# A change to a kernel

A Trainium2 kernel in raw Bass. Each change is traced through the code before it is run; then its result is given, and at the end why.

## The inputs

From the reference program:

~~~python
kernel_name = 'mk_early_fusion_d1_tok_img768_r4_749f57'
~~~

The reference program's inputs, by name, type and shape:

~~~text
x: float32 [64, 3, 224, 224]
txt: float32 [64, 32, 192]
L0_tok_proj_w: float32 [192, 3840]
L0_tok_proj_b: float32 [192]
L0_tok_gamma: float32 [192]
L0_tok_beta: float32 [192]
L0_attn_Wq: float32 [192, 192]
L0_attn_Wkv: float32 [384, 192]
L0_attn_Wproj: float32 [192, 192]
L0_ffn_w1: float32 [192, 96]
L0_ffn_b1: float32 [96]
L0_ffn_w2: float32 [96, 8]
L0_ffn_b2: float32 [8]
L0_ffn_down_w: float32 [8, 192, 256]
L0_ffn_down_b: float32 [8, 256]
L0_ffn_up_w: float32 [8, 256, 192]
L0_ffn_gamma: float32 [192]
L0_ffn_beta: float32 [192]
~~~

## The kernel

This version passes the check below. Parts that the changes do not touch are left out, as marked.

~~~python
import math
from contextlib import ExitStack
from concourse import bass, mybir
ALU = mybir.AluOpType
ACT = mybir.ActivationFunctionType
AX = mybir.AxisListType
F32 = mybir.dt.float32
F32R = mybir.dt.float32r
I32 = mybir.dt.int32
U32 = mybir.dt.uint32
ds = bass.ds
P = 128
# ... lines 13 to 28 left out
EXPERTS, DFF = 8, 256
# ... lines 30 to 34 left out
TILE = 512
def at_least(eng, sem, count):
    if not isinstance(count, int) or count > 0:
        eng.wait_ge(sem, count)
class Image:
    def __init__(self, jj, k, B):
        self.n = 8 * jj + k
        self.half = 4 * jj + k // 2
        self.quarter = 2 * jj + k // 4
        self.eighth = jj + k // 8
        self.par, self.quad, self.oct = k % 2, k % 4, k % 8
        self.pair = (k % 8) // 2
        self.live = not isinstance(self.n, int) or 0 <= self.n < B
# ... lines 48 to 58 left out
def region_rows(B):
    return B * N + TILE
def tile_count(B):
    return -(-((2 * B * N + EXPERTS * (TILE - 1)) // TILE) // 4) * 4
def stage_attention(nc, B, x_k, txt, w_center, w_halo, tok_b, tok_g, tok_beta, wqk, wv, wproj,
                    w1, b1, w2, b2, beta, tri_d, rank_d, token_d, ident_d, aug_d, h1_d, x2_d, xs_d, run):
    with ExitStack() as ctx:
        def sb(name, shape, dt=F32):
            return ctx.enter_context(nc.sbuf_tensor(name, shape, dt))
        def psum(name, shape):
            return ctx.enter_context(nc.psum_tensor(name, shape, F32))
        def sem(name):
            return ctx.enter_context(nc.semaphore(name))
# ... lines 72 to 145 left out
        names = """w_load center_in rows_in const_ready w_split
            tok_done tok_biased stats1 rstd1 centred h_ready stats2 rstd2 xn_once xn_ready
            xn_turned xh_ready xl_ready qk_done qh_ready ql_ready v_done v_ready
# ... lines 149 to 152 left out
            route_in route_exp route_chain chosen_ready largest_ready pick_chain counts_done counts_ready slotted beta_added""".split()
        s = {n: sem(n) for n in names}
        add_in = [sem(f"add_in{b}") for b in range(2)]
        x_in = [sem(f"x_in{b}") for b in range(2)]
        txt_in = [sem(f"txt_in{b}") for b in range(4)]
        q_in = [sem(f"q_in{b}") for b in range(2)]
        max_in = [sem(f"max_in{b}") for b in range(2)]
        h1_out = sem("h1_out")
        x2_out = [sem(f"x2_out{b}") for b in range(4)]
        sent = [sem(f"sent{b}") for b in range(4)]
# ... lines 163 to 168 left out
        def _(sp):
# ... lines 170 to 175 left out
            def load_text(im):
                at_least(sp, s["h1_ready"], im.n - 7)
                sp.dma_start(h[im.oct][PT:TOK, :, :], txt[im.n].rearrange("(t p) e -> p t e", p=TT)
                               ).then_inc(txt_in[im.quad], 16)
# ... lines 180 to 222 left out
            def load_qk(im):
                b, q = im.par, im.quad
# ... lines 225 to 233 left out
            def place_max(im):
                b, q = im.par, im.quad
# ... lines 236 to 284 left out
        def _(pool):
# ... lines 286 to 316 left out
            def add_beta(im):
# ... lines 318 to 320 left out
                nc.gpsimd.tensor_tensor(h1b[:], h1[:], bet[0:TOK].unsqueeze(1).broadcast_to([TOK, 2, E]), ALU.add
# ... lines 322 to 332 left out
            def below_largest(im):
                pool.wait_ge(s["largest_ready"], im.half + 1)
                tt(r8[0][:], lg[:], wide(r1[0]), ALU.subtract).then_inc(s["route_in"], 1)
            def gates(im):
# ... lines 337 to 340 left out
                link(n + 1, tt(r8[2][:], chosen[:], r8[1][:], ALU.mult))
                fold(n + 1, r1[3][:], r8[1], ALU.add)
                fold(n + 4, r1[4][:], r8[2], ALU.add)
                link(n + 8, tt(r1[5][:], r1[3][:], gate_eps[0:TOK], ALU.mult))
                link(n + 9, tt(r1[6][:], r1[4][:], r1[5][:], ALU.add))
                link(n + 10, tt(r1[7][:], r1[6][:], one_neg[0:TOK], ALU.pow))
                link(n + 11, tt(x2p[im.pair][:, :, EW:EW + EXPERTS], r8[2][:], wide(r1[7]), ALU.mult))
                link(n + 12, tt(x2p[im.pair][:, :, EW + EXPERTS:ROW], second[:],
                                token[0:TOK].broadcast_to([TOK, SUBS, EXPERTS]), ALU.add))
            def place(im):
# ... lines 351 to 356 left out
                link(n + 5, tt(r8[8][:], first[:], r8[7][:], ALU.mult))
                fold(n + 5, slot_f[:, :, 0:1], r8[8], ALU.add)
                link(n + 9, tt(r8[9][:], second[:], r8[7][:], ALU.mult))
# ... lines 360 to 364 left out
            def send(im, subs):
                k = im.pair
                for c in subs:
                    for e in range(2):
                        pool.indirect_dma_start(xs_d, bass.IndirectOffsetOnAxis(ap=slot[k][:, c, e:e + 1], axis=0),
                                                x2p[k][:, c, :], None).then_inc(sent[k], 16)
# ... lines 371 to 379 left out
            def step(at):
# ... lines 381 to 383 left out
                if at[9].live and at[9].par == 1:
                    send(at[9], range(2, SUBS))
# ... lines 386 to 393 left out
                if at[8].live and at[8].par == 1:
                    send(at[8], range(0, 2))
            run_steps(pool, B, step)
        @block.scalar
        def _(act):
            def high(dst, src, sem_name):
                nc.scalar.copy(dst, src).then_inc(s[sem_name], 1)
            def two_chunks(ps):
                return ps[:, 0:2 * N].rearrange("p (a n) -> p a n", a=2)
            def high_tokens(im):
# ... lines 404 to 406 left out
                high(x_h[:], two_chunks(ps_ox), "xh_ready")
# ... lines 408 to 415 left out
            def read_values(im):
                act.wait_ge(s["v_done"], im.n + 1)
                at_least(act, s["attended"], 3 * (im.n - 4) + 3)
                nc.scalar.copy(v[im.quad][:, :, :, 0:HD],
# ... lines 420 to 433 left out
            def read_attended(im, n):
# ... lines 435 to 438 left out
                nc.scalar.copy(o_t[:, n], ps_oy[:, 0:N]).then_inc(s["ot_ready"], 1)
# ... lines 440 to 448 left out
            def hidden_router(im):
# ... lines 450 to 452 left out
                nc.scalar.activation(u[:, :], ps_oz[0:W1N, 0:PN], ACT.Gelu, bias=b1s[:, 0:1]).then_inc(s["u_ready"], 1)
# ... lines 454 to 499 left out
        def _(pe):
# ... lines 501 to 530 left out
            def queries_keys(im, half):
                i = im.n
                if half == 0:
                    pe.wait_ge(s["xh_ready"], i + 1)
                    pe.wait_ge(s["xl_ready"], i + 1)
# ... lines 536 to 549 left out
            def max_scores(im, g):
                i, q = im.n, im.quad
# ... lines 552 to 562 left out
            def turn_max(im, newer):
                pe.wait_ge(s["max_read"], 6 * im.n + 6)
                if newer.live:
                    pe.wait_ge(s["v_ready"], newer.n + 1)
# ... lines 567 to 570 left out
            def key_scores(im, g):
                i, q = im.n, im.quad
# ... lines 573 to 583 left out
            def attend(im, n):
                i, b = im.n, im.quad
# ... lines 586 to 600 left out
            def output_tokens(im, newer):
                i = im.n
                pe.wait_ge(s["ot_ready"], 3 * i + 3)
                if newer.live:
                    pe.wait_ge(s["ql_ready"], 2 * newer.n + 1)
# ... lines 606 to 610 left out
            def turn_output(im, newer, older):
                pe.wait_ge(s["o_ready"], im.n + 1)
                if older.live:
                    pe.wait_ge(s["x2l_ready"], older.n + 1)
                if newer.live:
                    pe.wait_ge(s["ql_ready"], 2 * newer.n + 2)
                turn(o_n, ps_ox).then_inc(s["o_turned"], 1)
            def project_output(im, newer):
                pe.wait_ge(s["oh_ready"], im.n + 1)
                pe.wait_ge(s["ol_ready"], im.n + 1)
                if newer.live:
                    pe.wait_ge(s["ot_ready"], 3 * newer.n + 1)
# ... lines 623 to 627 left out
            def turn_x2(im, newer):
                pe.wait_ge(s["x2_ready"], im.n + 1)
                if newer.live:
                    pe.wait_ge(s["ql_ready"], 2 * newer.n + 2)
                turn(x2p[im.pair][:, 2 * im.par:2 * im.par + 2], ps_ox).then_inc(s["x2_turned"], 1)
            def router_hidden(im, newer):
                pe.wait_ge(s["x2h_ready"], im.n + 1)
                pe.wait_ge(s["x2l_ready"], im.n + 1)
                if newer.live:
                    pe.wait_ge(s["ql_ready"], 2 * newer.n + 1)
# ... lines 638 to 648 left out
            def counts(im, newer):
# ... lines 650 to 652 left out
                if newer.live:
                    pe.wait_ge(s["ql_ready"], 2 * newer.n + 1)
                picked = chosen[:].rearrange("p s e -> p (s e)")
                for c, pattern in enumerate((tri, ones)):
                    mm = pe.matmul(ps_oz[:, 384 + 32 * c:416 + 32 * c], pattern[0:TOK, :], picked, start=True, stop=True)
                mm.then_inc(s["counts_done"], 1)
            def step(at):
# ... lines 660 to 662 left out
                def scores(newer, g, k):
                    if at[4].live:
                        key_scores(at[4], k)
                    if newer.live:
                        max_scores(newer, g)
# ... lines 668 to 715 left out
        def _(dve):
# ... lines 717 to 733 left out
            for f, hi, lo in ((w1_f, w1_h, w1_l), (wqk_f, wqk_h, wqk_l), (wv_f, wv_h, wv_l), (wp_f, wp_h, wp_l)):
                nc.vector.tensor_tensor(lo[:], f[:], hi[:].bitcast(F32), ALU.subtract).then_inc(s["w_split"], 1)
# ... lines 736 to 738 left out
            def bias(im):
                i = im.n
                dve.wait_ge(s["tok_done"], i + 1)
                nc.vector.tensor_tensor(h_pre[0:PT], ps_tok[0:PT, 0:2 * E].rearrange("p (t e) -> p t e", t=2),
                                        tokb[0:PT].unsqueeze(1).broadcast_to([PT, 2, E]), ALU.add
# ... lines 744 to 753 left out
            def token_norm(im):
                i, b, q = im.n, im.par, im.oct
                dve.wait_ge(s["stats1"], i + 1)
                for t in range(2):
                    ins = nc.vector.scalar_tensor_tensor(h_gam[0:PT, t, :], h_pre[0:PT, t, :], mv[0:PT, t, 0:1],
                                                         tokg[0:PT, :], ALU.subtract, ALU.mult)
# ... lines 760 to 762 left out
                for t in range(2):
                    ins = nc.vector.scalar_tensor_tensor(h[q][0:PT, t, :], h_gam[0:PT, t, :], rstd[0:PT, t:t + 1],
                                                         tokbeta[0:PT, :], ALU.mult, ALU.add)
                ins.then_inc(s["h_ready"], 1)
                dve.wait_ge(s["h_ready"], i + 1)
                dve.wait_ge(txt_in[im.quad], 16 * (im.quarter + 1))
# ... lines 769 to 774 left out
            def norm2_scale(im):
# ... lines 776 to 778 left out
                for t in range(2):
                    ins = nc.vector.tensor_scalar(xn[:, t, 0:E], h[q][:, t, :], mv[:, 2 + t, 0:1],
                                                  rstd[:, 2 + t:3 + t], ALU.subtract, ALU.mult)
# ... lines 782 to 784 left out
            def low_parts(src, hi, lo, sem_name):
                nc.vector.tensor_tensor(lo[:, 0, :], src[:, 0:N], hi[:, 0, :].bitcast(F32), ALU.subtract)
                nc.vector.scalar_tensor_tensor(lo[:, 1, :], hi[:, 1, :].bitcast(F32), low_half[:, 0:1],
                                               src[:, N:2 * N], ALU.mult, ALU.add).then_inc(s[sem_name], 1)
            def low_tokens(im):
                dve.wait_ge(s["xh_ready"], im.n + 1)
                at_least(dve, s["v_done"], im.n)
                low_parts(ps_ox, x_h, x_l, "xl_ready")
            def low_qk(im, m):
                ps, slot = ((ps_oz, 1), (ps_ox, 0))[m]
                dve.wait_ge(s["qh_ready"], 2 * im.n + 1 + m)
                nc.vector.tensor_tensor(qk_c[:, 2 * m:2 * m + 2, slot, :],
                                        ps[0:96, 0:2 * N].rearrange("p (a n) -> p a n", a=2),
                                        qk_c[:, 2 * m:2 * m + 2, 1 - slot, :].bitcast(F32),
                                        ALU.subtract).then_inc(s["ql_ready"], 1)
# ... lines 800 to 807 left out
            def normalise(im):
# ... lines 809 to 816 left out
                for t in range(2):
                    ins = nc.vector.tensor_tensor(o_n[:, t, 0:E].rearrange("p (h d) -> p h d", h=HEADS),
                                                  o[t][:, :, 0:HD], r_sum[:, t].broadcast_to([TOK, HEADS, HD]),
                                                  ALU.mult)
# ... lines 821 to 843 left out
            def x2_scale(im):
# ... lines 845 to 848 left out
                for t in range(2):
                    ins = nc.vector.tensor_scalar(x2p[k][:, c + t, 0:E], h1[:, t, :], mv[:, 4 + t, 0:1],
                                                  rstd[:, 4 + t:5 + t], ALU.subtract, ALU.mult)
# ... lines 852 to 854 left out
            def low_x2(im):
                dve.wait_ge(s["x2h_ready"], im.n + 1)
                at_least(dve, s["w1_done"], im.half)
                nc.vector.tensor_tensor(x2_l[:, 0, im.par], ps_ox[:, 0:N], x2_h[:, 0, im.par].bitcast(F32), ALU.subtract)
                nc.vector.scalar_tensor_tensor(x2_l[:, 1, im.par], x2_h[:, 1, im.par].bitcast(F32), low_half[:, 0:1],
                                               ps_ox[:, N:2 * N], ALU.mult, ALU.add).then_inc(s["x2l_ready"], 1)
            def logits_in(im, busy):
# ... lines 862 to 866 left out
                nc.vector.tensor_tensor(lg[:], ps_oz[0:TOK, PN:PN + SUBS * EXPERTS].rearrange("p (s e) -> p s e", s=SUBS),
                                        b2s[0:TOK].unsqueeze(1).broadcast_to([TOK, SUBS, EXPERTS]), ALU.add
# ... lines 869 to 871 left out
            def pick(n, ins):
                ins.then_inc(s["pick_chain"], 1)
                dve.wait_ge(s["pick_chain"], n)
            def largest(n, dst, src, top):
                pick(n + 1, nc.vector.tensor_tensor(r8[3][:], src[:], wide(top), ALU.is_ge))
                pick(n + 2, nc.vector.tensor_tensor(r8[4][:], r8[3][:], rank[0:TOK], ALU.mult))
                pick(n + 3, nc.vector.tensor_reduce(r1[1][:, :, 0], r8[4][:], AX.X, ALU.max))
                pick(n + 4, nc.vector.tensor_tensor(dst[:], r8[4][:], wide(r1[1]), ALU.is_ge))
            def pick_first(im):
                m = im.half
                dve.wait_ge(s["lg_ready"], m + 1)
                at_least(dve, s["slotted"], m)
                nc.vector.tensor_reduce(r1[0][:, :, 0], lg[:], AX.X, ALU.max).then_inc(s["largest_ready"], 1)
                dve.wait_ge(s["largest_ready"], m + 1)
                largest(10 * m, first, lg, r1[0])
            def pick_second(im):
                m = im.half
                n = 10 * m + 4
                pick(n + 1, nc.vector.scalar_tensor_tensor(r8[6][:], first[:], TAKEN, lg[:], ALU.mult, ALU.add))
                pick(n + 2, nc.vector.tensor_reduce(r1[2][:, :, 0], r8[6][:], AX.X, ALU.max))
                largest(n + 2, second, r8[6], r1[2])
                nc.vector.tensor_tensor(chosen[:], first[:], second[:], ALU.add).then_inc(s["chosen_ready"], 1)
            def counts_in(im, busy):
                m = im.half
                dve.wait_ge(s["counts_done"], m + 1)
                if busy.live:
                    dve.wait_ge(s["o_tokens"], busy.n + 1)
                at_least(dve, s["slotted"], m)
                nc.vector.tensor_copy(counted[:].rearrange("p c s e -> p (c s e)"), ps_oz[:, 384:448]
                                      ).then_inc(s["counts_ready"], 1)
            def step(at):
                if at[1].live:
                    bias(at[1])
                if at[3].live:
                    read_max(at[3], 2)
                if at[1].live:
                    bias_moments(at[1])
                if at[2].live:
                    low_qk(at[2], 1)
                if at[3].live:
                    read_max(at[3], 3)
                if at[1].live:
                    token_norm(at[1])
                if at[3].live:
                    read_max(at[3], 4)
                if at[7].live and at[7].par == 1:
                    logits_in(at[7], at[5])
                if at[8].live and at[8].par == 1:
                    counts_in(at[8], at[5])
                if at[5].live:
                    normalise(at[5])
                if at[1].live:
                    norm2_scale(at[1])
                if at[3].live:
                    read_max(at[3], 5)
                if at[6].live:
                    low_x2(at[6])
                if at[7].live and at[7].par == 1:
                    pick_first(at[7])
                if at[5].live:
                    low_o(at[5])
                if at[2].live:
                    read_max(at[2], 0)
                if at[1].live:
                    low_tokens(at[1])
                if at[5].live:
                    residual(at[5])
                    h1_moments(at[5])
                if at[2].live:
                    read_max(at[2], 1)
                if at[1].live:
                    low_qk(at[1], 0)
                if at[7].live and at[7].par == 1:
                    pick_second(at[7])
                if at[5].live:
                    x2_scale(at[5])
            run_steps(dve, B, step)
class Tile:
    def __init__(self, jj, k, tiles):
        self.n = 4 * jj + k
        self.half = 2 * jj + k // 2
# ... lines 953 to 959 stand in the diff
    for t in range(-AHEAD, 4):
        step(around(0, t))
    with eng.Fori(1, tiles // 4 - 1) as jj:
        for k in range(4):
            step(around(jj, k))
    for t in range(tiles - 4, tiles + BEHIND):
        step(around(0, t))
def stage_experts(nc, B, run, xs_d, o_d, down_k, up_w, tables, ident_d):
    NT = tile_count(B)
    TH = -(-B * N // TILE)
    WD = 2 * DFF
    with ExitStack() as ctx:
        def sb(name, shape, dt=F32):
            return ctx.enter_context(nc.sbuf_tensor(name, shape, dt))
        def psum(name, shape):
            return ctx.enter_context(nc.psum_tensor(name, shape, F32))
        def sem(name):
            return ctx.enter_context(nc.semaphore(name))
        ident = sb("ident2", [P, P])
        low_half = sb("low_half2", [P, 1])
        zeros = sb("zeros", [P, 4 * ROW])
        table = sb("table", [P, 4 * NT + NT + TH + 2 * EXPERTS])
        wu_f = sb("wu_f", [P, MT, E])
        wu_h, wu_l = sb("wu_h", [P, MT, E], F32R), sb("wu_l", [P, MT, E], F32R)
        over = sb("over", [P, EXPERTS, TH])
        used = sb("used", [P, EXPERTS])
        full = sb("full", [P, EXPERTS])
        ends = sb("ends", [P, EXPERTS])
        past = sb("past", [P, NT, EXPERTS])
        past_end = sb("past_end", [P, NT, EXPERTS])
        mine = sb("mine", [P, NT, EXPERTS])
        hot = sb("hot", [P, NT, EXPERTS])
        owner, begun, live, offset, place, place_f = [sb(n, [P, NT]) for n in (
            "owner", "begun", "live", "offset", "place", "place_f")]
        place_i = sb("place_i", [P, NT], I32)
# ... lines 995 to 1001 stand in the diff
        x_l = [sb(f"fx_l{b}", [P, 2, TILE], F32R) for b in range(2)]
        z = [sb(f"z{b}", [P, 2, TILE]) for b in range(2)]
        z_h = [sb(f"z_h{b}", [P, 2, TILE], F32R) for b in range(2)]
        z_l = [sb(f"z_l{b}", [P, 2, TILE], F32R) for b in range(2)]
        o_g = [sb(f"o_g{b}", [P, 4, E]) for b in range(2)]
        fields = sb("fields", [P, 4, 2, EXPERTS])
        field = [sb(f"field{b}", [P, 4, 2]) for b in range(4)]
        empty = sb("empty", [P, 4])
        instead = sb("instead", [P, 4])
        dest = [sb(f"dest{b}", [P, 4], U32) for b in range(4)]
        spare = table[:, 0:4 * NT].rearrange("p (t a) -> p t a", a=4)
        tiles_c = table[:, 4 * NT:5 * NT]
        steps_c = table[:, 5 * NT:5 * NT + TH]
        experts_c = table[:, 5 * NT + TH:5 * NT + TH + EXPERTS]
        bases_c = table[:, 5 * NT + TH + EXPERTS:]
# ... lines 1017 to 1034 stand in the diff
            for e in range(EXPERTS):
                end = sp.value_load(end_i[0:1, e:e + 1], min_val=e * region_rows(B), max_val=(e + 1) * region_rows(B) - TILE)
                sp.dma_start(xs_d[ds(end, TILE), :].rearrange("(p a) e -> p (a e)", a=4), zeros[:, :]
                             ).then_inc(s["filled"], 16)
            sp.wait_ge(s["tables_ready"], 1)
            sp.wait_ge(s["filled"], 16 * EXPERTS)
            def load(t):
                b = t.par
                row = sp.value_load(place_i[0:1, ds(t.n, 1)], min_val=0, max_val=EXPERTS * region_rows(B) - TILE)
                free = t.n - 1
                at_least(sp, s["turned"], free)
# ... lines 1046 to 1085 stand in the diff
        @block.scalar
        def _(act):
            def high_x(t):
                act.wait_ge(s["turned"], t.n + 1)
# ... lines 1090 to 1114 stand in the diff
        @block.tensor
        def _(pe):
            def turn(t):
                b = t.par
                pe.wait_ge(x_in[b], 16 * (t.half + 1))
                at_least(pe, s["xl_ready"], t.n)
                for a in range(4):
                    pe.transpose(ps_x[:, 0, a * P:(a + 1) * P], xg[b][:, a, 0:P], ident[:, :])
                    mm = pe.transpose(ps_x[:, 1, a * P:(a + 1) * P], xg[b][:, a, P:EW], ident[:, :])
                mm.then_inc(s["turned"], 1)
            def contract(out_, lhs, rhs):
                for n, (a, c) in enumerate(zip(lhs, rhs)):
                    mm = pe.matmul(out_, a, c, start=(n == 0), stop=(n == len(lhs) - 1))
                return mm
# ... lines 1129 to 1135 stand in the diff
                    wl = [wd_l[t.quad][:, c * DFF + m * P:c * DFF + (m + 1) * P] for c in range(2)]
                    xh, xl = x_h[b], x_l[b]
                    contract(ps_d[:, m, 0:TILE], [wh[0], wl[0], wh[0], wh[1], wl[1]],
                             [xh[:, 0], xh[:, 0], xl[:, 0], xl[:, 1], xl[:, 1]]).then_inc(s["down_done"], 1)
            def up(t):
                b = t.par
                expert = pe.value_load(owner_i[0:1, ds(t.n, 1)], min_val=0, max_val=EXPERTS - 1)
                pe.wait_ge(s["zl_ready"], 2 * t.n + 2)
                at_least(pe, s["gated"], t.n - 1)
                w_hi, w_lo = ([part[:, ds(2 * expert + n, 1), :].rearrange("p a e -> p (a e)") for n in range(2)]
                              for part in (wu_h, wu_l))
                for a in range(4):
                    hi, lo = (part[b][:, :, a * P:(a + 1) * P] for part in (z_h, z_l))
                    mm = contract(ps_u[:, 2 * b + a // 2, (a % 2) * E:(a % 2 + 1) * E],
                                  [hi[:, 0], hi[:, 0], lo[:, 0], hi[:, 1], hi[:, 1], lo[:, 1]],
                                  [w_hi[0], w_lo[0], w_hi[0], w_hi[1], w_lo[1], w_hi[1]])
                mm.then_inc(s["up_done"], 1)
            def step(at):
                if at[1].live:
                    turn(at[1])
                if at[0].live:
                    down(at[0])
                if at[-1].live:
                    up(at[-1])
            pe.wait_ge(s["load"], 32)
            pe.wait_ge(s["up_split"], 2)
            pe.wait_ge(s["tables_ready"], 1)
            run_tiles(pe, NT, step)
        @block.vector
        def _(dve):
            nc.vector.memset(low_half[0:64, :], 0.0)
            nc.vector.memset(low_half[64:P, :], -1.0)
            tt, red = nc.vector.tensor_tensor, nc.vector.tensor_reduce
            def link(n, ins):
                ins.then_inc(s["table_chain"], 1)
                dve.wait_ge(s["table_chain"], n)
            def by_tile(a):
                return a.unsqueeze(2).broadcast_to([P, NT, EXPERTS])
            def by_expert(a):
                return a.unsqueeze(1).broadcast_to([P, NT, EXPERTS])
            dve.wait_ge(s["load"], 32)
            nc.vector.tensor_copy(end_i[:], run[:, 0]).then_inc(s["ends_ready"], 1)
            link(1, tt(used[:], run[:, 0], bases_c, ALU.subtract))
            link(2, tt(over[:], used[:].unsqueeze(2).broadcast_to([P, EXPERTS, TH]),
                       steps_c.unsqueeze(1).broadcast_to([P, EXPERTS, TH]), ALU.is_gt))
            link(3, red(full[:], over[:], AX.X, ALU.add))
            link(4, nc.vector.tensor_copy(ends[:, 0:1], full[:, 0:1]))
            for e in range(1, EXPERTS):
                link(4 + e, tt(ends[:, e:e + 1], ends[:, e - 1:e], full[:, e:e + 1], ALU.add))
            n = 3 + EXPERTS
            link(n + 1, tt(past[:], by_tile(tiles_c), by_expert(ends[:]), ALU.is_ge))
            link(n + 2, red(owner[:], past[:, :, 0:EXPERTS - 1], AX.X, ALU.add))
            link(n + 3, tt(past_end[:], past[:], by_expert(ends[:]), ALU.mult))
            link(n + 4, red(begun[:], past_end[:, :, 0:EXPERTS - 1], AX.X, ALU.max))
            link(n + 5, nc.vector.tensor_scalar(live[:], past[:, :, EXPERTS - 1], -1.0, 1.0, ALU.mult, ALU.add))
            link(n + 6, tt(offset[:], tiles_c, begun[:], ALU.subtract))
            link(n + 7, nc.vector.tensor_scalar(place[:], owner[:], float(region_rows(B)), None, ALU.mult))
            link(n + 8, nc.vector.scalar_tensor_tensor(place_f[:], offset[:], float(TILE), place[:], ALU.mult, ALU.add))
            link(n + 9, tt(place[:], place_f[:], live[:], ALU.mult))
            link(n + 10, tt(mine[:], by_expert(experts_c), by_tile(owner[:]), ALU.is_equal))
            link(n + 11, tt(hot[:], mine[:], by_tile(live[:]), ALU.mult))
            link(n + 12, nc.vector.tensor_copy(place_i[:], place[:]))
            nc.vector.tensor_copy(owner_i[:], owner[:]).then_inc(s["tables_ready"], 1)
# ... lines 1199 to 1209 stand in the diff
                b, q, n = t.par, t.quad, 4 * t.n
                dve.wait_ge(x_in[b], 16 * (t.half + 1))
                tt(fields[:], xg[b][:, :, EW:ROW].rearrange("p a (c e) -> p a c e", c=2),
                   hot[:, ds(t.n, 1), :].unsqueeze(1).broadcast_to([P, 4, 2, EXPERTS]), ALU.mult
                   ).then_inc(s["pick_chain"], 1)
                dve.wait_ge(s["pick_chain"], n + 1)
                red(field[q][:], fields[:], AX.X, ALU.add).then_inc(s["pick_chain"], 1)
                dve.wait_ge(s["pick_chain"], n + 2)
                nc.vector.tensor_scalar(empty[:], field[q][:, :, 1], 0.0, None, ALU.is_equal).then_inc(s["pick_chain"], 1)
                dve.wait_ge(s["pick_chain"], n + 3)
                tt(instead[:], empty[:], spare[:, ds(t.n, 1), :].rearrange("p t a -> p (t a)"), ALU.mult
                   ).then_inc(s["pick_chain"], 1)
                dve.wait_ge(s["pick_chain"], n + 4)
                at_least(dve, o_out[b], 64 * (t.half - 1))
                nc.vector.scalar_tensor_tensor(dest[q][:], field[q][:, :, 1], -1.0, instead[:], ALU.add, ALU.add
                                               ).then_inc(s["picked"], 1)
            def low_hidden(t):
                b = t.par
                at_least(dve, s["up_done"], t.n - 1)
                for m in range(2):
                    dve.wait_ge(s["zh_ready"], 2 * t.n + m + 1)
                    tt(z_l[b][:, m, :], z[b][:, m, :], z_h[b][:, m, :].bitcast(F32), ALU.subtract
                       ).then_inc(s["zl_ready"], 1)
            def gate(t):
                b = t.par
                dve.wait_ge(s["up_done"], t.n + 1)
                at_least(dve, o_out[b], 64 * t.half)
                for a in range(2):
                    ins = tt(o_g[b][:, 2 * a:2 * a + 2, :],
                             ps_u[:, 2 * b + a, 0:2 * E].rearrange("p (a e) -> p a e", a=2),
                             field[t.quad][:, 2 * a:2 * a + 2, 0:1].broadcast_to([P, 2, E]), ALU.mult)
                ins.then_inc(s["gated"], 1)
            def step(at):
                if at[-2].live:
                    gate(at[-2])
                if at[1].live:
                    low_x(at[1])
                    pick(at[1])
                if at[0].live:
                    low_hidden(at[0])
            run_tiles(dve, NT, step)
def stage_combine(nc, B, o_d, x2_d, h1_d, gamma, out):
    K = 6 if B * N % (6 * P) == 0 else 3
    ROWS = K * P
    STEPS = B * N // ROWS
    DEEP = 4
    with ExitStack() as ctx:
        def sb(name, shape, dt=F32):
            return ctx.enter_context(nc.sbuf_tensor(name, shape, dt))
        def sem(name):
            return ctx.enter_context(nc.semaphore(name))
        gam = sb("gam", [P, E])
        eps = sb("eps3", [P, K])
        neg_half = sb("neg_half3", [P, K])
        neg_one = sb("neg_one3", [P, K])
        wait_pad = sb("wait_pad3", [P, 1])
        parts = [sb(f"parts{b}", [P, K, 2, E]) for b in range(DEEP)]
        x2 = [sb(f"cx2{b}", [P, K, E]) for b in range(DEEP)]
        h1b = [sb(f"ch1b{b}", [P, K, E]) for b in range(DEEP)]
        both = sb("both", [P, K, E])
        y = [sb(f"y{b}", [P, K, E]) for b in range(DEEP)]
        y_n = [sb(f"y_n{b}", [P, K, E]) for b in range(DEEP)]
        y_g = [sb(f"y_g{b}", [P, K, E]) for b in range(DEEP)]
        y_o = [sb(f"y_o{b}", [P, K, E]) for b in range(2)]
        stats = sb("cstats", [P, K, 6])
        mv = [sb(f"cmv{b}", [P, K, 2]) for b in range(DEEP)]
        var_eps = sb("cvar", [P, K])
        rstd = [sb(f"crstd{b}", [P, K]) for b in range(DEEP)]
        shift = [sb(f"cshift{b}", [P, K]) for b in range(DEEP)]
        minus = sb("cminus", [P, K])
        names = """consts const_in both_ready y_ready stats_chain moments root rstd_ready shift_chain shift_ready
            scaled weighted out_ready""".split()
        s = {n: sem("c_" + n) for n in names}
        in_sems = [sem(f"c_in{b}") for b in range(DEEP)]
        stored = [sem(f"c_stored{b}") for b in range(2)]
        out_rows = out.rearrange("b n e -> (b n) e")
        block = ctx.enter_context(nc.Block())
        @block.sync
        def _(sp):
            sp.dma_start(gam[:, :], gamma).then_inc(s["const_in"], 16)
            def load(j):
# ... lines 1291 to 1301 left out
            for j in range(DEEP):
                load(j)
            for j in range(STEPS):
# ... lines 1305 to 1307 left out
                if j + DEEP < STEPS:
                    load(j + DEEP)
# ... lines 1310 to 1312 left out
        def _(pool):
            nc.gpsimd.memset(eps[:], LN_EPS).then_inc(s["consts"], 1)
            nc.gpsimd.memset(neg_half[:], -0.5).then_inc(s["consts"], 1)
            nc.gpsimd.memset(neg_one[:], -1.0).then_inc(s["consts"], 1)
            pool.wait_ge(s["consts"], 3)
            pool.wait_ge(s["const_in"], 16)
            def root(j):
# ... lines 1320 to 1325 left out
                nc.gpsimd.tensor_tensor(minus[:], mv[b][:, :, 0], neg_one[:], ALU.mult).then_inc(s["shift_chain"], 1)
                pool.wait_ge(s["shift_chain"], j + 1)
                nc.gpsimd.tensor_tensor(shift[b][:], minus[:], rstd[b][:], ALU.mult).then_inc(s["shift_ready"], 1)
            def weigh(j):
# ... lines 1330 to 1332 left out
                nc.gpsimd.tensor_tensor(y_g[b][:], y_n[b][:], gam[:].unsqueeze(1).broadcast_to([P, K, E]),
                                        ALU.mult).then_inc(s["weighted"], 1)
# ... lines 1335 to 1340 left out
        def _(act):
            for j in range(STEPS):
# ... lines 1343 to 1346 left out
                for c in range(K):
                    ins = nc.scalar.activation(y_n[b][:, c, :], y[b][:, c, :], ACT.Identity,
                                               bias=shift[b][:, c:c + 1], scale=rstd[b][:, c:c + 1])
# ... lines 1350 to 1379 left out
def early_fusion(nc, x_k, txt, w_center, w_halo, tok_b, tok_g, tok_beta, wqk, wv, wproj,
                 w1, b1, w2, b2, down_k, up_w, gamma, beta, tri, rank, token, tables, ident, out):
# ... lines 1382 to 1386 left out
    o_d = nc.dram_tensor("o_d", (2 * B * N + TILE * tile_count(B), E), F32, kind="Internal").ap()
    with ExitStack() as ctx:
# ... lines 1389 to 1391 left out
        stage_experts(nc, B, run, xs_d, o_d, down_k, up_w, tables, ident)
    stage_combine(nc, B, o_d, x2_d.rearrange("b n e -> (b n) e"), h1_d.rearrange("b n e -> (b n) e"), gamma, out)
def kernel(**inputs):
# ... lines 1395 to 1425 left out
    down_k = np.concatenate([down[:, 0:P], down[:, P + np.arange(P) % 64],
# ... lines 1427 to 1431 left out
    spare = 1.0 + 2 * B * N + TILE * tiles[:, None] + 4 * part[:, None, None] + np.arange(4)
    steps = np.arange(-(-B * N // TILE)) * TILE
    tables = np.concatenate([spare.reshape(P, -1), *(np.broadcast_to(v, (P, len(v))) for v in (
        tiles, steps, np.arange(EXPERTS), np.arange(EXPERTS) * region_rows(B)))], axis=1).astype(np.float32)
    named = {
# ... lines 1437 to 1440 left out
        "down_k": down_k, "up_w": a["ffn_up_w"].reshape(EXPERTS * DFF, E),
# ... lines 1442 to 1455 left out
~~~

## The check

Each version is built for the chip and then run in the instruction-level simulator with its race detector on. The run must end, and the outputs must be finite and agree with the reference within bounds. A version can fail by a data race, a semaphore race, a deadlock, NaN or inf, wrong values, a read of memory that it has not written, or a refusal by the build. The simulator fills memory that was never written with NaN and refuses most reads of bytes that still belong to an earlier tile. The race detector takes semaphore waits and drains, with what follows from them, as order. Queue order serves between TensorE's matmuls and transposes, except in the row-tile case below; on another engine it does not order a compute instruction's write after an earlier compute instruction's read, whatever the distance. It also counts as data races, when nothing orders them, two engines on one PSUM bank and 32-partition quadrant, reads included; two matmuls from different row tiles of one tiling mode into one bank and quadrant; and two Pool instructions in which different Q7 cores both read or both write the same 16 partitions, the cores being counted from each operand's start partition. A wait on an engine's compute instruction covers its earlier compute instructions. Most reads of SBUF or PSUM bytes last written under another tensor's name are refused, padding included.

## Change 1, to the kernel above

~~~diff
--- before.py
+++ after.py
@@ -953,7 +953,7 @@
         self.quarter = jj + k // 4
         self.par, self.quad = k % 2, k % 4
         self.live = not isinstance(self.n, int) or 0 <= self.n < tiles
-AHEAD, BEHIND = 3, 2
+AHEAD, BEHIND = 2, 2
 def run_tiles(eng, tiles, step):
     def around(jj, k):
         return {d: Tile(jj, k + d, tiles) for d in range(-BEHIND, AHEAD + 1)}
@@ -995,7 +995,10 @@
         owner_i = sb("owner_i", [P, NT], I32)
         end_i = sb("end_i", [P, EXPERTS], I32)
         xg = [sb(f"xg{b}", [P, 4, ROW]) for b in range(2)]
-        wd = [sb(f"wd{b}", [P, WD + 2]) for b in range(4)]
+        wd = sb("wd", [P, EXPERTS, WD + 2])
+        wd_bias = [sb(f"wd_bias{b}", [P, 2]) for b in range(4)]
+        all_h, all_l = sb("all_h", [P, EXPERTS, WD], F32R), sb("all_l", [P, EXPERTS, WD], F32R)
+        send_pad = sb("send_pad", [P, 1])
         wd_h = [sb(f"wd_h{b}", [P, WD], F32R) for b in range(4)]
         wd_l = [sb(f"wd_l{b}", [P, WD], F32R) for b in range(4)]
         x_h = [sb(f"fx_h{b}", [P, 2, TILE], F32R) for b in range(2)]
@@ -1017,18 +1020,18 @@
         ps_x = psum("ps_x", [P, 2, 512])
         ps_d = psum("ps_d", [P, 2, 512])
         ps_u = psum("ps_u", [P, 4, 512])
-        names = """load up_load consts up_split table_chain ends_ready tables_ready filled
-            turned xh_ready xl_ready wh_ready wl_ready picked pick_chain
+        names = """load up_load down_load down_high down_low bias_ready consts up_split table_chain ends_ready tables_ready filled
+            turned xh_ready xl_ready wh_ready picked pick_chain
             down_done z_ready zh_ready zl_ready up_done gated""".split()
         s = {n: sem("f_" + n) for n in names}
         x_in = [sem(f"f_x_in{b}") for b in range(2)]
-        wd_in = [sem(f"f_wd_in{b}") for b in range(4)]
         o_out = [sem(f"f_o_out{b}") for b in range(2)]
         block = ctx.enter_context(nc.Block())
         @block.sync
         def _(sp):
             sp.dma_start(table[:, :], tables).then_inc(s["load"], 16)
             sp.dma_start(ident[:, :], ident_d).then_inc(s["load"], 16)
+            sp.dma_start(wd[:], down_k.rearrange("e p c -> p e c")).then_inc(s["down_load"], 16)
             sp.dma_start(wu_f[:], up_w.rearrange("(m p) e -> p m e", p=P)).then_inc(s["up_load"], 16)
             sp.wait_ge(s["consts"], 1)
             sp.wait_ge(s["ends_ready"], 1)
@@ -1046,40 +1049,29 @@
                 at_least(sp, s["picked"], free)
                 sp.dma_start(xg[b][:].rearrange("p a e -> p (a e)"),
                              xs_d[ds(row, TILE), :].rearrange("(p a) e -> p (a e)", a=4)).then_inc(x_in[b], 16)
-            def load_down(t):
-                expert = sp.value_load(owner_i[0:1, ds(t.n, 1)], min_val=0, max_val=EXPERTS - 1)
-                at_least(sp, s["z_ready"], 2 * t.n - 6)
-                sp.dma_start(wd[t.quad][:, :], down_k[ds(expert, 1)].rearrange("a p c -> p (a c)")
-                             ).then_inc(wd_in[t.quad], 16)
             def step(at):
-                if at[3].live:
-                    load_down(at[3])
                 if at[2].live:
                     load(at[2])
             run_tiles(sp, NT, step)
         @block.gpsimd
         def _(pool):
-            def low_down(t, older):
-                if older.live:
-                    pool.wait_ge(s["picked"], older.n + 1)
-                    pool.wait_ge(s["gated"], older.n + 1)
-                pool.wait_ge(s["wh_ready"], t.n + 1)
-                at_least(pool, s["down_done"], 2 * t.n - 6)
-                nc.gpsimd.tensor_tensor(wd_l[t.quad][:], wd[t.quad][:, 0:WD], wd_h[t.quad][:].bitcast(F32), ALU.subtract
-                                        ).then_inc(s["wl_ready"], 1)
-            def send(t, newer):
-                if not newer.live:
-                    pool.wait_ge(s["picked"], t.n + 1)
-                    pool.wait_ge(s["gated"], t.n + 1)
+            def send(t):
+                pool.wait_ge(s["picked"], t.n + 1)
+                pool.wait_ge(s["gated"], t.n + 1)
+                nc.gpsimd.tensor_tensor(send_pad[:], send_pad[:], send_pad[:], ALU.mult)
                 for a in range(4):
                     pool.indirect_dma_start(o_d, bass.IndirectOffsetOnAxis(ap=dest[t.quad][:, a:a + 1], axis=0),
                                             o_g[t.par][:, a, :], None).then_inc(o_out[t.par], 16)
             nc.gpsimd.memset(zeros[:], 0.0).then_inc(s["consts"], 1)
+            nc.gpsimd.memset(send_pad[:], 1.0).then_inc(s["consts"], 1)
+            pool.wait_ge(s["consts"], 2)
+            for e in range(0, EXPERTS, 4):
+                pool.wait_ge(s["down_high"], e // 4 + 1)
+                nc.gpsimd.tensor_tensor(all_l[:, e:e + 4, :], wd[:, e:e + 4, 0:WD], all_h[:, e:e + 4, :].bitcast(F32),
+                                        ALU.subtract).then_inc(s["down_low"], 1)
             def step(at):
-                if at[2].live:
-                    low_down(at[2], at[-2])
                 if at[-2].live:
-                    send(at[-2], at[2])
+                    send(at[-2])
             run_tiles(pool, NT, step)
             for b in range(2):
                 pool.wait_ge(o_out[b], 32 * NT)
@@ -1090,25 +1082,30 @@
                 at_least(act, s["down_done"], 2 * t.n - 2)
                 nc.scalar.copy(x_h[t.par][:], ps_x[:, :, 0:TILE]).then_inc(s["xh_ready"], 1)
             def high_down(t):
-                act.wait_ge(wd_in[t.quad], 16 * (t.quarter + 1))
-                at_least(act, s["down_done"], 2 * t.n - 6)
-                nc.scalar.copy(wd_h[t.quad][:], wd[t.quad][:, 0:WD]).then_inc(s["wh_ready"], 1)
+                expert = act.value_load(owner_i[0:1, ds(t.n, 1)], min_val=0, max_val=EXPERTS - 1)
+                nc.scalar.copy(wd_h[t.quad][:, :].unsqueeze(1), all_h[:, ds(expert, 1), :]).then_inc(s["wh_ready"], 1)
+                nc.scalar.copy(wd_bias[t.quad][:, :].unsqueeze(1), wd[:, ds(expert, 1), WD:WD + 2]
+                               ).then_inc(s["bias_ready"], 1)
             def hidden(t):
                 b = t.par
+                act.wait_ge(s["bias_ready"], t.n + 1)
                 at_least(act, s["up_done"], t.n - 1)
                 for m in range(2):
                     act.wait_ge(s["down_done"], 2 * t.n + m + 1)
-                    nc.scalar.activation(z[b][:, m, :], ps_d[:, m, 0:TILE], ACT.Gelu, bias=wd[t.quad][:, WD + m:WD + m + 1]
+                    nc.scalar.activation(z[b][:, m, :], ps_d[:, m, 0:TILE], ACT.Gelu, bias=wd_bias[t.quad][:, m:m + 1]
                                          ).then_inc(s["z_ready"], 1)
                     act.wait_ge(s["z_ready"], 2 * t.n + m + 1)
                     nc.scalar.copy(z_h[b][:, m, :], z[b][:, m, :]).then_inc(s["zh_ready"], 1)
+            act.wait_ge(s["down_load"], 16)
+            for e in range(0, EXPERTS, 4):
+                nc.scalar.copy(all_h[:, e:e + 4, :], wd[:, e:e + 4, 0:WD]).then_inc(s["down_high"], 1)
             act.wait_ge(s["up_load"], 16)
             nc.scalar.copy(wu_h[:], wu_f[:]).then_inc(s["up_split"], 1)
+            act.wait_ge(s["tables_ready"], 1)
             def step(at):
                 if at[1].live:
                     high_x(at[1])
-                if at[2].live:
-                    high_down(at[2])
+                    high_down(at[1])
                 if at[0].live:
                     hidden(at[0])
             run_tiles(act, NT, step)
@@ -1129,7 +1126,7 @@
             def down(t):
                 b = t.par
                 pe.wait_ge(s["xl_ready"], t.n + 1)
-                pe.wait_ge(s["wl_ready"], t.n + 1)
+                pe.wait_ge(s["wh_ready"], t.n + 1)
                 for m in range(2):
                     at_least(pe, s["z_ready"], 2 * t.n + m - 1)
                     wh = [wd_h[t.quad][:, c * DFF + m * P:c * DFF + (m + 1) * P] for c in range(2)]
@@ -1199,11 +1196,14 @@
             dve.wait_ge(s["up_split"], 1)
             tt(wu_l[:], wu_f[:], wu_h[:].bitcast(F32), ALU.subtract).then_inc(s["up_split"], 1)
             dve.wait_ge(s["tables_ready"], 1)
+            dve.wait_ge(s["down_low"], 2)
             def low_x(t):
                 b = t.par
+                expert = dve.value_load(owner_i[0:1, ds(t.n, 1)], min_val=0, max_val=EXPERTS - 1)
                 dve.wait_ge(s["xh_ready"], t.n + 1)
                 at_least(dve, s["down_done"], 2 * t.n - 2)
                 tt(x_l[b][:, 0, :], ps_x[:, 0, 0:TILE], x_h[b][:, 0, :].bitcast(F32), ALU.subtract)
+                nc.vector.tensor_copy(wd_l[t.quad][:, :].unsqueeze(1), all_l[:, ds(expert, 1), :])
                 nc.vector.scalar_tensor_tensor(x_l[b][:, 1, :], x_h[b][:, 1, :].bitcast(F32), low_half[:, 0:1],
                                                ps_x[:, 1, 0:TILE], ALU.mult, ALU.add).then_inc(s["xl_ready"], 1)
             def pick(t):
~~~

### Trace

1. The diff, in order.
- `AHEAD` 3→2: keys of `around`, first trip of `run_tiles`.
- Buffers: four `wd` slots become one `wd` [P,8,514]. New are `wd_bias`, `all_h`, `all_l` and `send_pad` [P,1].
- Semaphores: `wl_ready` and `wd_in` go; `down_load`, `down_high`, `down_low` and `bias_ready` come.
- SP: one DMA of all of `down_k` into `wd`; `load_down` goes.
- Pool: `low_down` goes; `send` gains an in-place `tensor_tensor` on `send_pad`. A second `consts` increment and two subtracts into `all_l` are added.
- ACT: `high_down` copies `all_h[expert]` to `wd_h` and the biases to `wd_bias`; a prelude fills `all_h`.
- PE: `down` waits `wh_ready` in place of `wl_ready`.
- DVE: waits `down_low` 2; `low_x` copies `all_l[expert]` to `wd_l`.

2. Trips with `AHEAD` 2. The remaining steps use `at[2]`, `at[1]`, `at[0]`, `at[-1]` and `at[-2]`, all keys of `range(-2, 3)`. The first trip, t = -2, has `at[2].n = 0`; the last, t = NT+1, has `at[-2].n = NT-1`. The Fori covers centres 4 to NT-5. No tile is missed.

3. Space. WD is 512. `wd` is 16448 bytes, `all_h` and `all_l` 32768 together, `wd_bias` 32; the old `wd` gave back 8224. Growth is about 40 KiB. The total depends on B through NT and TH and is not formed here. The shapes that do not depend on B come near 160 KiB with E = 192, under the 208 KiB that the Trainium skill's SBUF page gives. No refusal follows from that.

4. Weight load. `wd[:]` takes `down_k` as "p e c": destination dim 0 is the partition and each run is 514 floats. ACT waits `down_load` 16, the only increment. Then `all_h[:, 0:4]` and `[:, 4:8]` increment `down_high` to 1 and 2. Pool waits `e // 4 + 1`, that is 1 and 2, so it reads `wd` after the DMA through ACT's wait. `down_low` reaches 2, and DVE waits for 2 before any `low_x`. Every first read has its writer.

5. Does ACT read its own `all_h` too early in `high_down`? No own wait on `down_high` is printed. `high_x(0)` comes first in that step and waits `turned` 1. PE's `turn(0)` follows `pe.wait_ge(s["up_split"], 2)`. One of those two counts is ACT's `wu_h` copy, queued after both `all_h` copies, and a wait covers earlier instructions of the engine. Closed by `act.wait_ge(s["turned"], t.n + 1)`.

6. Reuse of `wd_h` and `wd_l`. At t = 4 slot 0 was last read by `down(0)`. `high_x(4)` waits `down_done` 6, which means downs 0 to 2 have ended, and `high_down(4)` follows it. `low_x(4)` waits the same count before its `tensor_copy`. PE's `down(4)` waits `wh_ready` 5 for `wd_h`. For `wd_l` it waits `xl_ready` 5, incremented on the instruction queued after the copy. Both sides close.

7. `wd_bias`. `hidden(t)` waits `bias_ready` t+1. At t = 4 slot 0 is rewritten. Its reader, `hidden(0)`, has been waited on by ACT itself through `act.wait_ge(s["z_ready"], 2 * t.n + m + 1)`. The write after the read is ordered.

8. Operands. `owner_i` is read by ACT and DVE after `tables_ready` 1. The range 0 to 7 fits `all_h`, `all_l` and `wd`. The shapes are [P,1,512] on both sides, or [P,1,2] for the biases. The dynamic step is in the free dimension, as in PE's `ds(2 * expert + n, 1)`. Pool touches SBUF only.

9. Prelude cycle? SP needs `consts` 1, from the `zeros` memset, which waits for nothing. Pool then needs `consts` 2, its own, and `down_high`, from ACT, which needs a DMA that SP has already issued. DVE builds the tables before it waits `up_split` 1 and `down_low` 2. ACT waits `tables_ready` only after `wu_h`. No cycle.

10. `consts` now has two increments and SP waits for 1. Can `send_pad`'s increment meet it first? Both come from Pool, and each core takes its share of the second memset after the first, so the first count is that of `zeros`. Closed.

11. `dest` and `o_g`. `send(t)` waits `picked` and `gated` t+1. `gate(t)` waits `o_out[b]` 64·half, which means the send of t-2 has landed. `pick(t)` waits 64·(half-1), the send of t-4. Moving the waits out of `low_down` loses nothing, since every `send` now has both.

12. `send_pad`. The memset is ordered before the first use by `pool.wait_ge(s["consts"], 2)`. Then each `send` issues `nc.gpsimd.tensor_tensor(send_pad[:], send_pad[:], send_pad[:], ALU.mult)`, which reads and writes the same bytes and carries no `then_inc`. Is tile 1's write ordered after tile 0's read? Between them Pool issues four DMAs and waits `picked` 2 and `gated` 2.

13. Following those waits back: `gate(1)` has half 0, so `at_least(dve, o_out[1], 0)` emits nothing. `pick(1)` likewise waits for nothing of Pool's. A middle trip: `gate(5)` waits `o_out[1]` 128, the sends of tiles 1 and 3. If those completions stand for Pool's earlier instructions at all, they reach the pad of tile 3, not that of tile 4. So the pads of tiles 4 and 5 are joined by queue order alone.

14. Does queue order serve here? The check states that outside TensorE it does not order a write after an earlier read, whatever the distance. The pad of tile 0 reads `send_pad` and the pad of tile 1 writes it. On the chip each core works on its own 16 partitions in order, so per the Trainium skill's GPSIMD page the bytes would come out right; the detector's stated rule does not grant that order. One doubt remains: each pad overwrites what it read, so a detector that drops reads once their own instruction has written would see only a write after a write and a read after a write on one engine. The rule quoted does not name those two.

15. Values. `all_l` is `wd - all_h`, as `wd_l` was per tile, and the copies carry the same rounded parts. The bias columns WD and WD+1 are as before. The pad holds 1.0·1.0. No wrong value or NaN follows.

16. Weighing. Weights, biases, slot reuse and the prelude all close. The one open place is the in-place pad: consecutive sends write `send_pad` after an earlier read of it with no wait on the first, on every schedule, from tile 1 on. The forecast is a data race on `send_pad`, held with moderate confidence because of the doubt in step 14. The SBUF total is a lesser risk.

Verdict before the run: it fails with a data race (chance of passing: 42 in 100).

### Result

The version failed with a data race.

~~~text
RaceCondition: Single-core race (core 0)
READ(send_pad) without proper synchronization with prior op WRITE(send_pad) which is Pool instruction #1627, but this READ is only synchronized with Pool instructions through #1626.
Prior Instruction I-12874 :  PL TensorTensor wait:S[f_gated]>=1 out=[dt.float32@send_pad_set:[[1, 128], [1, 1]]] in=[dt.float32@send_pad_set:[[1, 128], [1, 1]], dt.float32@send_pad_set:[[1, 128], [1, 1]]] op=AluOpType.mult 
Current Instruction I-12889 :  PL TensorTensor wait:S[f_gated]>=2 out=[dt.float32@send_pad_set:[[1, 128], [1, 1]]] in=[dt.float32@send_pad_set:[[1, 128], [1, 1]], dt.float32@send_pad_set:[[1, 128], [1, 1]]] op=AluOpType.mult 
~~~

## Trying a fix

Steps 13 and 14 found the unordered pads. I-12874 is tile 0's pad (`f_gated` 1), Pool #1627; I-12889 is tile 1's (`f_gated` 2), ordered only through #1626. The reported pair is the read after the write. Each pad needs its predecessor's completion count.

~~~diff
--- before.py
+++ after.py
@@ -1022,5 +1022,5 @@
         ps_u = psum("ps_u", [P, 4, 512])
         names = """load up_load down_load down_high down_low bias_ready consts up_split table_chain ends_ready tables_ready filled
-            turned xh_ready xl_ready wh_ready picked pick_chain
+            turned xh_ready xl_ready wh_ready picked pick_chain padded
             down_done z_ready zh_ready zl_ready up_done gated""".split()
         s = {n: sem("f_" + n) for n in names}
@@ -1057,7 +1057,8 @@
         def _(pool):
             def send(t):
+                at_least(pool, s["padded"], t.n)
                 pool.wait_ge(s["picked"], t.n + 1)
                 pool.wait_ge(s["gated"], t.n + 1)
-                nc.gpsimd.tensor_tensor(send_pad[:], send_pad[:], send_pad[:], ALU.mult)
+                nc.gpsimd.tensor_tensor(send_pad[:], send_pad[:], send_pad[:], ALU.mult).then_inc(s["padded"], 1)
                 for a in range(4):
                     pool.indirect_dma_start(o_d, bass.IndirectOffsetOnAxis(ap=dest[t.quad][:, a:a + 1], axis=0),
~~~

Send t waits for t completed pads, so its read and write of `send_pad` follow the previous pad; tile 0 needs no wait beyond `consts` 2. Each increment is already made earlier in Pool's order, so no deadlock arises. One semaphore is added, which returns the count to that of the passing kernel, and no space. The run stopped early, so a fault in the Fori trips could still be hidden, but the other slots close on recount. Chance of passing: 86 in 100.

The patched version passed the check.

The run confirms that ordering each pad behind its predecessor's completion removes the reported race, and that no further fault shows in the trips that the left-out B gives; the patched version was not run on a chip. The patch cures the fault, since the added wait is real order. It gives up only the chance that one pad starts before the preceding one has completed; the resident weights and the split loads stay. No other printed place needs the same mend.

## Why change 1 failed

The deciding rule is the check's: semaphore waits and drains, with what follows from them, give order, and between compute instructions queue order serves only between TensorE's matmuls and transposes, except in the row-tile case. The message applies it to a read after a write on Pool. Before the change there was no pad and no tile to chain.

Only the checker objects: the pad multiplies 1.0 by 1.0, a stale read gives 1.0 too, and no printed line but the next pad reads the result. A chip run of this version: not run.

The trace in hindsight. Step 12 found the line and the missing `then_inc`, and step 13 showed that no wait reaches the preceding pad. Steps 14 and 16 put the weight on the other hazard of the same two instructions, a write of `send_pad` after an earlier read. The message reports the read after the write, which step 14 left as a doubt. The result settles that doubt: queue order on Pool does not cover such a read.

The byte counts (16448, 32768, 8224) and the waits (6 for tile 4, 128 for tile 5) recount correctly. Step 3's figure near 160 KiB rests on an E whose line is left out. The patched version keeps those large buffers and built, so space was no fault.

To carry over. When a change adds a scratch instruction that reads its own output on an engine other than TensorE, check that a semaphore wait or a drain, or what follows from one, orders each repetition after the preceding one. Test the read after the write as well as the write after the read.
